# Deeper pipelining of the pair products (more rounded buffers, rounding further ahead, lagged low parts) and set-up scratch laid over the moments buffer

A Trainium2 kernel in raw Bass, reviewed for correctness before it was run.

## The reference

~~~python
import numpy as np
import jax
import jax.numpy as jnp
def _softmax(x, axis=-1):
    return jax.nn.softmax(x, axis=axis)
def _gelu(x):
    return jax.nn.gelu(x, approximate=True)
def _silu(x):
    return jax.nn.silu(x)
def _sigmoid(x):
    return jax.nn.sigmoid(x)
def _layernorm(x, axis=-1, eps=1e-05):
    m = jnp.mean(x, axis=axis, keepdims=True)
    v = jnp.var(x, axis=axis, keepdims=True)
    return (x - m) / jnp.sqrt(v + eps)
def _scatter_add(tgt, idx, src, axis=0):
    return tgt.at[idx].add(src)
def _segment_sum(src, seg, n):
    return jax.ops.segment_sum(src, seg, n)
kernel_name = 'mk_dlrm_tower_d1_rec_r8_c3a659'
def setup_inputs(seed: int=0):
    np.random.seed(seed)
    _w = jnp.asarray
    def _rec_inputs():
        import jax
        import jax.numpy as jnp
        _tk = jax.random.key(seed)
        dense_ctx = jax.random.normal(jax.random.fold_in(_tk, 190), (2048, 16), jnp.float32)
        ids = jnp.stack([jax.random.randint(jax.random.fold_in(_tk, 200 + f), (2048,), 0, v, jnp.int32) for f, v in enumerate([1000, 1250, 12500, 12500, 125000, 125000, 1000, 1000, 1000, 125000, 125000, 1250, 1000, 12500, 1250, 1250, 12500, 1000, 1250, 125000, 1250, 1000, 125000, 1000, 125000, 1000, 1250, 1000, 1250, 1250, 1000, 12500, 125000, 1250, 125000, 1250, 1250, 1000, 1250])], axis=1)
        tbl_0 = 0.05 * jax.random.normal(jax.random.fold_in(_tk, 500 + 0), (1000, 16), jnp.float32)
        tbl_1 = 0.05 * jax.random.normal(jax.random.fold_in(_tk, 500 + 1), (1250, 16), jnp.float32)
        tbl_2 = 0.05 * jax.random.normal(jax.random.fold_in(_tk, 500 + 2), (12500, 16), jnp.float32)
        tbl_3 = 0.05 * jax.random.normal(jax.random.fold_in(_tk, 500 + 3), (12500, 16), jnp.float32)
        tbl_4 = 0.05 * jax.random.normal(jax.random.fold_in(_tk, 500 + 4), (125000, 16), jnp.float32)
        tbl_5 = 0.05 * jax.random.normal(jax.random.fold_in(_tk, 500 + 5), (125000, 16), jnp.float32)
        tbl_6 = 0.05 * jax.random.normal(jax.random.fold_in(_tk, 500 + 6), (1000, 16), jnp.float32)
        tbl_7 = 0.05 * jax.random.normal(jax.random.fold_in(_tk, 500 + 7), (1000, 16), jnp.float32)
        tbl_8 = 0.05 * jax.random.normal(jax.random.fold_in(_tk, 500 + 8), (1000, 16), jnp.float32)
        tbl_9 = 0.05 * jax.random.normal(jax.random.fold_in(_tk, 500 + 9), (125000, 16), jnp.float32)
        tbl_10 = 0.05 * jax.random.normal(jax.random.fold_in(_tk, 500 + 10), (125000, 16), jnp.float32)
        tbl_11 = 0.05 * jax.random.normal(jax.random.fold_in(_tk, 500 + 11), (1250, 16), jnp.float32)
        tbl_12 = 0.05 * jax.random.normal(jax.random.fold_in(_tk, 500 + 12), (1000, 16), jnp.float32)
        tbl_13 = 0.05 * jax.random.normal(jax.random.fold_in(_tk, 500 + 13), (12500, 16), jnp.float32)
        tbl_14 = 0.05 * jax.random.normal(jax.random.fold_in(_tk, 500 + 14), (1250, 16), jnp.float32)
        tbl_15 = 0.05 * jax.random.normal(jax.random.fold_in(_tk, 500 + 15), (1250, 16), jnp.float32)
        tbl_16 = 0.05 * jax.random.normal(jax.random.fold_in(_tk, 500 + 16), (12500, 16), jnp.float32)
        tbl_17 = 0.05 * jax.random.normal(jax.random.fold_in(_tk, 500 + 17), (1000, 16), jnp.float32)
        tbl_18 = 0.05 * jax.random.normal(jax.random.fold_in(_tk, 500 + 18), (1250, 16), jnp.float32)
        tbl_19 = 0.05 * jax.random.normal(jax.random.fold_in(_tk, 500 + 19), (125000, 16), jnp.float32)
        tbl_20 = 0.05 * jax.random.normal(jax.random.fold_in(_tk, 500 + 20), (1250, 16), jnp.float32)
        tbl_21 = 0.05 * jax.random.normal(jax.random.fold_in(_tk, 500 + 21), (1000, 16), jnp.float32)
        tbl_22 = 0.05 * jax.random.normal(jax.random.fold_in(_tk, 500 + 22), (125000, 16), jnp.float32)
        tbl_23 = 0.05 * jax.random.normal(jax.random.fold_in(_tk, 500 + 23), (1000, 16), jnp.float32)
        tbl_24 = 0.05 * jax.random.normal(jax.random.fold_in(_tk, 500 + 24), (125000, 16), jnp.float32)
        tbl_25 = 0.05 * jax.random.normal(jax.random.fold_in(_tk, 500 + 25), (1000, 16), jnp.float32)
        tbl_26 = 0.05 * jax.random.normal(jax.random.fold_in(_tk, 500 + 26), (1250, 16), jnp.float32)
        tbl_27 = 0.05 * jax.random.normal(jax.random.fold_in(_tk, 500 + 27), (1000, 16), jnp.float32)
        tbl_28 = 0.05 * jax.random.normal(jax.random.fold_in(_tk, 500 + 28), (1250, 16), jnp.float32)
        tbl_29 = 0.05 * jax.random.normal(jax.random.fold_in(_tk, 500 + 29), (1250, 16), jnp.float32)
        tbl_30 = 0.05 * jax.random.normal(jax.random.fold_in(_tk, 500 + 30), (1000, 16), jnp.float32)
        tbl_31 = 0.05 * jax.random.normal(jax.random.fold_in(_tk, 500 + 31), (12500, 16), jnp.float32)
        tbl_32 = 0.05 * jax.random.normal(jax.random.fold_in(_tk, 500 + 32), (125000, 16), jnp.float32)
        tbl_33 = 0.05 * jax.random.normal(jax.random.fold_in(_tk, 500 + 33), (1250, 16), jnp.float32)
        tbl_34 = 0.05 * jax.random.normal(jax.random.fold_in(_tk, 500 + 34), (125000, 16), jnp.float32)
        tbl_35 = 0.05 * jax.random.normal(jax.random.fold_in(_tk, 500 + 35), (1250, 16), jnp.float32)
        tbl_36 = 0.05 * jax.random.normal(jax.random.fold_in(_tk, 500 + 36), (1250, 16), jnp.float32)
        tbl_37 = 0.05 * jax.random.normal(jax.random.fold_in(_tk, 500 + 37), (1000, 16), jnp.float32)
        tbl_38 = 0.05 * jax.random.normal(jax.random.fold_in(_tk, 500 + 38), (1250, 16), jnp.float32)
        _rk = jax.random.fold_in(_tk, 7)
        W_top1 = 0.0606339 * jax.random.normal(jax.random.fold_in(_tk, 801), (272, 512), jnp.float32)
        W_top2 = 0.0441942 * jax.random.normal(jax.random.fold_in(_tk, 802), (512, 256), jnp.float32)
        W_top3 = 0.0625 * jax.random.normal(jax.random.fold_in(_tk, 803), (256, 1), jnp.float32)
        b_top1 = jnp.zeros((512,), jnp.float32)
        b_top2 = jnp.zeros((256,), jnp.float32)
        return (dense_ctx, ids, tbl_0, tbl_1, tbl_2, tbl_3, tbl_4, tbl_5, tbl_6, tbl_7, tbl_8, tbl_9, tbl_10, tbl_11, tbl_12, tbl_13, tbl_14, tbl_15, tbl_16, tbl_17, tbl_18, tbl_19, tbl_20, tbl_21, tbl_22, tbl_23, tbl_24, tbl_25, tbl_26, tbl_27, tbl_28, tbl_29, tbl_30, tbl_31, tbl_32, tbl_33, tbl_34, tbl_35, tbl_36, tbl_37, tbl_38, W_top1, b_top1, W_top2, b_top2, W_top3)
    dense_ctx, ids, tbl_0, tbl_1, tbl_2, tbl_3, tbl_4, tbl_5, tbl_6, tbl_7, tbl_8, tbl_9, tbl_10, tbl_11, tbl_12, tbl_13, tbl_14, tbl_15, tbl_16, tbl_17, tbl_18, tbl_19, tbl_20, tbl_21, tbl_22, tbl_23, tbl_24, tbl_25, tbl_26, tbl_27, tbl_28, tbl_29, tbl_30, tbl_31, tbl_32, tbl_33, tbl_34, tbl_35, tbl_36, tbl_37, tbl_38, W_top1, b_top1, W_top2, b_top2, W_top3 = _rec_inputs()
    def _L0_rec_setup():
        import jax, jax.numpy as jnp
        import numpy as np
        B, M0, D = (256, 39, 16)
        CIN_SIZE = [128, 128]
        def _cin(inputs, weights):
            X0 = inputs
            Xi = inputs
            res = []
            for W in weights:
                mi = Xi.shape[1]
                z = jnp.einsum('bmd,bnd->bdmn', X0, Xi)
                z = z.reshape(z.shape[0], z.shape[1], M0 * mi)
                Xi = jnp.einsum('bdp,po->bod', z, W)
                res.append(Xi)
            res = jnp.concatenate(res, axis=1)
            return jnp.sum(res, axis=-1)
        key = jax.random.key(seed)
        k1, k2, k3 = jax.random.split(key, 3)
        inputs = jax.random.normal(k1, (B, M0, D), dtype=jnp.float32)
        W0 = jax.random.normal(k2, (M0 * M0, CIN_SIZE[0]), dtype=jnp.float32) * 0.05
        W1 = jax.random.normal(k3, (M0 * CIN_SIZE[0], CIN_SIZE[1]), dtype=jnp.float32) * 0.05
        return {'inputs': inputs, 'W0': W0, 'W1': W1}
    _L0_rec_all = _L0_rec_setup()
    _L0_rec_in = {k: v for k, v in _L0_rec_all.items() if k in ('W0', 'W1')}
    del _L0_rec_all
    return {'dense_ctx': dense_ctx, 'ids': ids, 'tbl_0': tbl_0, 'tbl_1': tbl_1, 'tbl_2': tbl_2, 'tbl_3': tbl_3, 'tbl_4': tbl_4, 'tbl_5': tbl_5, 'tbl_6': tbl_6, 'tbl_7': tbl_7, 'tbl_8': tbl_8, 'tbl_9': tbl_9, 'tbl_10': tbl_10, 'tbl_11': tbl_11, 'tbl_12': tbl_12, 'tbl_13': tbl_13, 'tbl_14': tbl_14, 'tbl_15': tbl_15, 'tbl_16': tbl_16, 'tbl_17': tbl_17, 'tbl_18': tbl_18, 'tbl_19': tbl_19, 'tbl_20': tbl_20, 'tbl_21': tbl_21, 'tbl_22': tbl_22, 'tbl_23': tbl_23, 'tbl_24': tbl_24, 'tbl_25': tbl_25, 'tbl_26': tbl_26, 'tbl_27': tbl_27, 'tbl_28': tbl_28, 'tbl_29': tbl_29, 'tbl_30': tbl_30, 'tbl_31': tbl_31, 'tbl_32': tbl_32, 'tbl_33': tbl_33, 'tbl_34': tbl_34, 'tbl_35': tbl_35, 'tbl_36': tbl_36, 'tbl_37': tbl_37, 'tbl_38': tbl_38, 'W_top1': W_top1, 'b_top1': b_top1, 'W_top2': W_top2, 'b_top2': b_top2, 'W_top3': W_top3, 'L0_rec_W0': _L0_rec_in['W0'], 'L0_rec_W1': _L0_rec_in['W1']}
def reference(dense_ctx, ids, tbl_0, tbl_1, tbl_2, tbl_3, tbl_4, tbl_5, tbl_6, tbl_7, tbl_8, tbl_9, tbl_10, tbl_11, tbl_12, tbl_13, tbl_14, tbl_15, tbl_16, tbl_17, tbl_18, tbl_19, tbl_20, tbl_21, tbl_22, tbl_23, tbl_24, tbl_25, tbl_26, tbl_27, tbl_28, tbl_29, tbl_30, tbl_31, tbl_32, tbl_33, tbl_34, tbl_35, tbl_36, tbl_37, tbl_38, W_top1, b_top1, W_top2, b_top2, W_top3, L0_rec_W0, L0_rec_W1):
    import jax
    import jax.numpy as jnp
    def _L0_rec_ref(inputs, W0, W1):
        import jax, jax.numpy as jnp
        import numpy as np
        B, M0, D = (256, 39, 16)
        CIN_SIZE = [128, 128]
        def _cin(inputs, weights):
            X0 = inputs
            Xi = inputs
            res = []
            for W in weights:
                mi = Xi.shape[1]
                z = jnp.einsum('bmd,bnd->bdmn', X0, Xi)
                z = z.reshape(z.shape[0], z.shape[1], M0 * mi)
                Xi = jnp.einsum('bdp,po->bod', z, W)
                res.append(Xi)
            res = jnp.concatenate(res, axis=1)
            return jnp.sum(res, axis=-1)
        return _cin(inputs, [W0, W1])
    e = jnp.stack([tbl_0[ids[:, 0]], tbl_1[ids[:, 1]], tbl_2[ids[:, 2]], tbl_3[ids[:, 3]], tbl_4[ids[:, 4]], tbl_5[ids[:, 5]], tbl_6[ids[:, 6]], tbl_7[ids[:, 7]], tbl_8[ids[:, 8]], tbl_9[ids[:, 9]], tbl_10[ids[:, 10]], tbl_11[ids[:, 11]], tbl_12[ids[:, 12]], tbl_13[ids[:, 13]], tbl_14[ids[:, 14]], tbl_15[ids[:, 15]], tbl_16[ids[:, 16]], tbl_17[ids[:, 17]], tbl_18[ids[:, 18]], tbl_19[ids[:, 19]], tbl_20[ids[:, 20]], tbl_21[ids[:, 21]], tbl_22[ids[:, 22]], tbl_23[ids[:, 23]], tbl_24[ids[:, 24]], tbl_25[ids[:, 25]], tbl_26[ids[:, 26]], tbl_27[ids[:, 27]], tbl_28[ids[:, 28]], tbl_29[ids[:, 29]], tbl_30[ids[:, 30]], tbl_31[ids[:, 31]], tbl_32[ids[:, 32]], tbl_33[ids[:, 33]], tbl_34[ids[:, 34]], tbl_35[ids[:, 35]], tbl_36[ids[:, 36]], tbl_37[ids[:, 37]], tbl_38[ids[:, 38]]], axis=1)
    z = _L0_rec_ref(e, L0_rec_W0, L0_rec_W1)
    z = z.reshape(z.shape[0], -1)
    h = jnp.concatenate([z, dense_ctx], axis=1)
    h = jnp.maximum(h @ W_top1 + b_top1, 0.0)
    h = jnp.maximum(h @ W_top2 + b_top2, 0.0)
    y = h @ W_top3
    return y
_drawn_inputs = setup_inputs
def setup_inputs(seed=0):
    import zlib
    import numpy as np
    out = dict(_drawn_inputs(seed))
    spreads = {'b_top1': (0.0, 0.1), 'b_top2': (0.0, 0.1)}
    factors = {'tbl_0': 4.73,
     'tbl_1': 5.096,
     'tbl_2': 4.778,
     'tbl_3': 4.89,
     'tbl_4': 5.072,
     'tbl_5': 5.033,
     'tbl_6': 4.721,
     'tbl_7': 4.87,
     'tbl_8': 4.947,
     'tbl_9': 4.482,
     'tbl_10': 5.142,
     'tbl_11': 4.948,
     'tbl_12': 4.611,
     'tbl_13': 4.404,
     'tbl_14': 4.701,
     'tbl_15': 4.867,
     'tbl_16': 5.071,
     'tbl_17': 4.909,
     'tbl_18': 5.043,
     'tbl_19': 5.257,
     'tbl_20': 4.966,
     'tbl_21': 4.949,
     'tbl_22': 4.85,
     'tbl_23': 4.776,
     'tbl_24': 4.554,
     'tbl_25': 4.54,
     'tbl_26': 5.05,
     'tbl_27': 5.105,
     'tbl_28': 4.838,
     'tbl_29': 4.625,
     'tbl_30': 5.026,
     'tbl_31': 4.465,
     'tbl_32': 4.956,
     'tbl_33': 4.819,
     'tbl_34': 4.756,
     'tbl_35': 4.885,
     'tbl_36': 4.896,
     'tbl_37': 4.903,
     'tbl_38': 5.258,
     'L0_rec_W1': 5.119}
    for name, (base, spread) in spreads.items():
        noise = np.random.default_rng([zlib.crc32(name.encode()), seed]).standard_normal(out[name].shape)
        drawn = base * np.exp(spread * noise) if base else spread * noise
        out[name] = jnp.asarray(drawn.astype(out[name].dtype))
    for name, factor in factors.items():
        out[name] = (out[name] * factor).astype(out[name].dtype)
    return out
~~~

## The kernel before

This version passed the check below.

~~~python
import numpy as np
import concourse.bass as bass
from concourse import mybir
from contextlib import ExitStack
F32, F32R, BF16, I32 = mybir.dt.float32, mybir.dt.float32r, mybir.dt.bfloat16, mybir.dt.int32
ACT, ALU = mybir.ActivationFunctionType, mybir.AluOpType
BATCH, FIELDS, DIM = 2048, 39, 16
OUT = 128
DENSE, HID1, HID2 = 16, 512, 256
P = 128
TILE = 128
SUPER = 256
CHUNK = 32
COLS = CHUNK * DIM
N_SUPER = BATCH // SUPER
CHUNKS = SUPER // CHUNK
TILE_CHUNKS = TILE // CHUNK
PARTS = 3
ROWS = PARTS * FIELDS
ROTATIONS = ((0, 1, 6, 31, 0), (0, 2, 12, 23, 13), (0, 3, 7, 22))
SLOTS = 5
SLOT_DMAS = [16 * sum(u < len(r) for r in ROTATIONS) for u in range(SLOTS)]
SLOT_PAIRS = ((0, 1), (0, 2), (1, 2), (0, 3), (1, 3), (2, 3), (0, 4))
GROUPS = len(SLOT_PAIRS)
LAST_ROWS = 2 * FIELDS
SUBS = COLS // P
SUB_SAMPLES = P // DIM
MOMENTS = FIELDS + 1
TURN = DIM // 2
Z_BUFS = 4
HIGH_AHEAD = 2
MOMENTS_AT = 3
CIN2_STEP = -(-FIELDS // (GROUPS * (TILE_CHUNKS - 1)))
GATHERED = FIELDS * 16
def split_chunk(k, start):
    return k % TILE_CHUNKS == (2 if start and k < TILE_CHUNKS else 1)
def shared_uses(k, start, last):
    at = k % TILE_CHUNKS
    if start and k < TILE_CHUNKS:
        uses = {2: [(0, "base"), (2, "diag")], 3: [(0, "turn0"), (2, "turn1"), (4, "base"), (5, "diag")]}.get(at)
    else:
        uses = {2: [(0, "base"), (2, "diag"), (4, "turn0"), (6, "turn1")], 3: [(1, "base"), (3, "diag")]}.get(at)
    uses = uses or [(0, "base"), (2, "diag")]
    if last and k == CHUNKS - 1:
        uses = [u for u in uses if u[1] != "base"]
    if last and k >= TILE_CHUNKS:
        uses = [u for u in uses if "turn" not in u[1]]
    return uses
def group_rows(g):
    return ROWS if g < GROUPS - 1 else LAST_ROWS
def tower(nc, dense_t, ids, tables, pair_w, w1, w_top1a, w_top1b, b_top1, w_top2, b_top2, w_top3,
          select_const, ident_const, mask_const, out):
    ctx = ExitStack()
    with ctx:
        def sb(name, shape, dt=F32):
            return ctx.enter_context(nc.sbuf_tensor(name, shape, dt))
        def sem(name):
            return ctx.enter_context(nc.semaphore(name))
        pair_raw = sb("pair_raw", [ROWS, GROUPS, 2, OUT])
        w0_sb = sb("w0_sb", [ROWS, GROUPS, OUT])
        w0_high = sb("w0_high", [ROWS, GROUPS, OUT], F32R)
        w0_low = sb("w0_low", [ROWS, GROUPS, OUT], F32R)
        w1_sb = sb("w1_sb", [OUT, FIELDS, OUT])
        top1a_sb = sb("top1a_sb", [P, 2, HID1])
        top1b_sb = sb("top1b_sb", [DENSE, HID1])
        top2_sb = sb("top2_sb", [P, HID1 // P, HID2])
        top3_sb = sb("top3_sb", [P, HID2 // P])
        bias1_sb = sb("bias1_sb", [P, HID1 // P])
        bias2_sb = sb("bias2_sb", [P, HID2 // P])
        dense_sb = sb("dense_sb", [DENSE, BATCH])
        select_raw = sb("select_raw", [ROWS, ROWS])
        select_sb = sb("select_sb", [ROWS, ROWS], BF16)
        ident_raw = sb("ident_raw", [P, P])
        ident_sb = sb("ident_sb", [P, P], BF16)
        ident_f32 = ident_raw
        mask_sb = sb("mask_sb", [P, SUB_SAMPLES])
        ids_sb = sb("ids_sb", [P, 2 * N_SUPER + 2, FIELDS], I32)
        idx_sb = sb("idx_sb", [P, 2, 2, FIELDS], I32)
        emb = sb("emb", [P, 2, 2, FIELDS * DIM])
        rest = sb("rest", [P, FIELDS * DIM])
        parts = sb("parts", [P, PARTS, FIELDS * DIM], BF16)
        cols = sb("cols", [ROWS, 2, TILE * DIM], BF16)
        slots = sb("slots", [ROWS, 2, SLOTS, COLS])
        pairs = sb("pairs", [ROWS, Z_BUFS, COLS])
        pairs_high = sb("pairs_high", [ROWS, Z_BUFS, COLS], F32R)
        pairs_low = sb("pairs_low", [ROWS, Z_BUFS, COLS], F32R)
        x1_turned = sb("x1_turned", [OUT, COLS])
        x1_sb = sb("x1_sb", [P, 2, SUBS * OUT])
        diag = sb("diag", [P, 2, SUBS, SUB_SAMPLES, MOMENTS])
        moments = sb("moments", [OUT, 2, MOMENTS, TILE])
        res_sb = sb("res_sb", [P, 2, SUPER])
        hid1_sb = sb("hid1_sb", [P, HID1 // P, SUPER])
        hid2_sb = sb("hid2_sb", [P, HID2 // P, SUPER])
        y_sb = sb("y_sb", [1, SUPER])
        waited = sb("waited", [1, 2])
        cin1_ps = [ctx.enter_context(nc.psum_tensor(f"cin1_ps{i}", [OUT, COLS], F32)) for i in range(2)]
        x1_ps = ctx.enter_context(nc.psum_tensor("x1_ps", [P, SUBS * OUT], F32))
        cin2_ps = ctx.enter_context(nc.psum_tensor("cin2_ps", [OUT, TILE], F32))
        mom_ps = [ctx.enter_context(nc.psum_tensor(f"mom_ps{i}", [P, 512], F32)) for i in range(2)]
        misc_ps = ctx.enter_context(nc.psum_tensor("misc_ps", [P, 512], F32))
        top_ps = ctx.enter_context(nc.psum_tensor("top_ps", [P, 2, SUPER], F32))
        turn_ps = misc_ps[:, :].bitcast(BF16).rearrange("p (d b) -> p d b", b=TILE)
        MOM = SUB_SAMPLES * MOMENTS
        ids_loaded, idx_ready = sem("ids_loaded"), sem("idx_ready")
        gathered = [sem(f"gathered{t}") for t in range(2)]
        sel_loaded, pair_loaded, w1_loaded, top_loaded = (
            sem("sel_loaded"), sem("pair_loaded"), sem("w1_loaded"), sem("top_loaded"))
        waited_ready = sem("waited_ready")
        const_ready, ones_ready, w0_ready = sem("const_ready"), sem("ones_ready"), sem("w0_ready")
        high_done, rest_done, middle_done, split_done = (
            sem("high_done"), sem("rest_done"), sem("middle_done"), sem("split_done"))
        turned, cols_done = sem("turned"), sem("cols_done")
        base_sel, base_done = sem("base_sel"), sem("base_done")
        slot_loaded = [[sem(f"slot_loaded{b}_{u}") for u in range(SLOTS)] for b in range(2)]
        pairs_done, pairs_used = sem("pairs_done"), sem("pairs_used")
        pairs_rounded, pairs_split = sem("pairs_rounded"), sem("pairs_split")
        cin1_done, x1_turn, x1_done = sem("cin1_done"), sem("x1_turn"), sem("x1_done")
        diag_sel, diag_done = sem("diag_sel"), sem("diag_done")
        mom_sum, mom_done = sem("mom_sum"), sem("mom_done")
        cin2_sum, res_done = sem("cin2_sum"), sem("res_done")
        hid1_sum, hid1_done = sem("hid1_sum"), sem("hid1_done")
        hid2_sum, hid2_done = sem("hid2_sum"), sem("hid2_done")
        y_sum, y_done, y_stored = sem("y_sum"), sem("y_done"), sem("y_stored")
        def at_least(eng, semaphore, value):
            if not isinstance(value, int) or value > 0:
                eng.wait_ge(semaphore, value)
        def over_superblocks(eng, one):
            one(0)
            with eng.Fori(1, N_SUPER - 1) as sb_i:
                one(sb_i)
            one(N_SUPER - 1)
        def is_last(s):
            return isinstance(s, int) and s == N_SUPER - 1
        block = ctx.enter_context(nc.Block())
        @block.sync
        def _(sp):
            def rotate(c, k):
                sp.wait_ge(base_done, c + 1)
                b = k % 2
                for u in range(1, SLOTS):
                    for j in range(PARTS):
                        if u < len(ROTATIONS[j]):
                            r = ROTATIONS[j][u]
                            sp.dma_start(slots[j * FIELDS:(j + 1) * FIELDS, b, u, :],
                                         slots[r:r + FIELDS, b, 0, :]).then_inc(slot_loaded[b][u], 16)
            sp.dma_start(ids_sb[:, :, :], ids).then_inc(ids_loaded, 16)
            sp.dma_start(select_raw[:, :], select_const).then_inc(sel_loaded, 16)
            sp.dma_start(ident_raw[:, :], ident_const).then_inc(sel_loaded, 16)
            sp.dma_start(mask_sb[:, :], mask_const).then_inc(sel_loaded, 16)
            sp.dma_start(pair_raw[:, :, :, :], pair_w).then_inc(pair_loaded, 16)
            sp.dma_start(w1_sb[:, :, :], w1).then_inc(w1_loaded, 16)
            for dst, src in ((top1a_sb, w_top1a), (top1b_sb, w_top1b), (top2_sb, w_top2),
                             (top3_sb, w_top3), (bias1_sb, b_top1), (bias2_sb, b_top2),
                             (dense_sb, dense_t)):
                sp.dma_start(dst.ap(), src).then_inc(top_loaded, 16)
            def store_y(s):
                at_least(sp, y_done, s + 1)
                sp.dma_start(out[bass.ds(s * SUPER, SUPER), :].rearrange("b o -> o b"),
                             y_sb[:, :]).then_inc(y_stored, 16)
            rotate(0, 0)
            def superblock(s):
                start = isinstance(s, int) and s == 0
                for k in range(CHUNKS):
                    if not (is_last(s) and k == CHUNKS - 1):
                        rotate(CHUNKS * s + k + 1, (k + 1) % CHUNKS)
                    if k == CHUNKS - 1 and not start:
                        store_y(s - 1)
            over_superblocks(sp, superblock)
            store_y(N_SUPER - 1)
            sp.wait_ge(y_stored, 16 * N_SUPER)
        @block.gpsimd
        def _(pool):
            nc.gpsimd.memset(diag[:, 0], 0.0).then_inc(ones_ready, 1)
            nc.gpsimd.memset(diag[:, 1], 0.0).then_inc(ones_ready, 1)
            def superblock(s, b):
                for t in range(2):
                    for f in range(FIELDS):
                        pool.indirect_dma_start(
                            out=emb[:, b, t, f * DIM:(f + 1) * DIM], out_offset=None, in_=tables[f],
                            in_offset=bass.IndirectOffsetOnAxis(ap=idx_sb[:, b, t, f:f + 1], axis=0),
                        ).then_inc(gathered[t], 16)
            def before_next(s):
                for t in range(2):
                    pool.wait_ge(gathered[t], GATHERED * (s + 1))
                pool.wait_ge(idx_ready, s + 2)
                at_least(pool, rest_done, 2 * s)
                pool.wait_ge(waited_ready, s + 1)
                nc.gpsimd.tensor_tensor(waited[:, 1:2], waited[:, 0:1], waited[:, 0:1], ALU.add).then_inc(waited_ready, 1)
            nc.gpsimd.memset(waited[:, :], 0.0).then_inc(waited_ready, 1)
            pool.wait_ge(waited_ready, 1)
            pool.wait_ge(idx_ready, 1)
            superblock(0, 0)
            before_next(0)
            with pool.Fori(0, N_SUPER // 2 - 1) as pair:
                superblock(2 * pair + 1, 1)
                before_next(2 * pair + 1)
                superblock(2 * pair + 2, 0)
                before_next(2 * pair + 2)
            superblock(N_SUPER - 1, 1)
        @block.scalar
        def _(act):
            act.wait_ge(sel_loaded, 48)
            nc.scalar.copy(select_sb[:, :], select_raw[:, :]).then_inc(const_ready, 1)
            nc.scalar.copy(ident_sb[:, :], ident_raw[:, :]).then_inc(const_ready, 1)
            def high_part(s, t):
                act.wait_ge(gathered[t], GATHERED * (s + 1))
                at_least(act, turned, 2 * (2 * s + t))
                nc.scalar.copy(parts[:, 0, :], emb[:, s % 2, t, :]).then_inc(high_done, 1)
            def middle_part(s, t):
                act.wait_ge(rest_done, 2 * s + t + 1)
                nc.scalar.copy(parts[:, 1, :], rest[:, :]).then_inc(middle_done, 1)
            def store_cols(s, t, half):
                act.wait_ge(turned, 2 * (2 * s + t) + half + 1)
                dst = cols[:, t, :].rearrange("p (b d) -> p b d", d=DIM)[:, :, half * TURN:(half + 1) * TURN]
                nc.scalar.copy(dst, turn_ps[:ROWS].rearrange("p d b -> p b d")).then_inc(cols_done, 1)
            def store_base(c, k):
                act.wait_ge(base_sel, c + 1)
                at_least(act, pairs_done, GROUPS * (c - 1))
                nc.scalar.copy(slots[:, k % 2, 0, :], misc_ps[:ROWS, :]).then_inc(base_done, 1)
            def round_pairs(c, k, g):
                n, r, b = GROUPS * c + g, group_rows(g), (GROUPS * k + g) % Z_BUFS
                act.wait_ge(pairs_done, n + 1)
                at_least(act, pairs_used, n + 1 - Z_BUFS)
                nc.scalar.copy(pairs_high[:r, b, :], pairs[:r, b, :]).then_inc(pairs_rounded, 1)
            def store_cin1(c, k):
                act.wait_ge(pairs_used, GROUPS * (c + 1))
                at_least(act, x1_turn, c)
                nc.scalar.copy(x1_turned[:, :], cin1_ps[k % 2][:, :]).then_inc(cin1_done, 1)
            def store_x1(c, k):
                act.wait_ge(x1_turn, c + 1)
                at_least(act, mom_sum, SUBS * (c - 1))
                nc.scalar.copy(x1_sb[:, k % 2, :], x1_ps[:, :]).then_inc(x1_done, 1)
            def store_moments(c, k, j):
                act.wait_ge(mom_sum, SUBS * c + j + 1)
                first = (k % TILE_CHUNKS * SUBS + j) * SUB_SAMPLES
                nc.scalar.copy(moments[:, k // TILE_CHUNKS, :, first:first + SUB_SAMPLES],
                               mom_ps[j % 2][:, :MOM].rearrange("p (b m) -> p m b", m=MOMENTS)).then_inc(mom_done, 1)
            def store_results(s, t):
                act.wait_ge(cin2_sum, 2 * s + t + 1)
                at_t = slice(t * TILE, (t + 1) * TILE)
                nc.scalar.copy(res_sb[:, 0, at_t], moments[:, t, FIELDS, :]).then_inc(res_done, 1)
                nc.scalar.copy(res_sb[:, 1, at_t], cin2_ps[:, :]).then_inc(res_done, 1)
            def hidden1(s, half):
                act.wait_ge(hid1_sum, 2 * s + half + 1)
                for j in range(2):
                    o = 2 * half + j
                    nc.scalar.activation(hid1_sb[:, o, :], top_ps[:, j, :], ACT.Relu,
                                         bias=bias1_sb[:, o:o + 1]).then_inc(hid1_done, 1)
            def hidden2(s):
                act.wait_ge(hid2_sum, s + 1)
                for j in range(HID2 // P):
                    nc.scalar.activation(hid2_sb[:, j, :], top_ps[:, j, :], ACT.Relu,
                                         bias=bias2_sb[:, j:j + 1]).then_inc(hid2_done, 1)
            def store_result(s):
                act.wait_ge(y_sum, s + 1)
                at_least(act, y_stored, 16 * s)
                nc.scalar.copy(y_sb[:, :], top_ps[0:1, 0, :]).then_inc(y_done, 1)
            TOP_STEPS = [lambda s: hidden1(s, 0), lambda s: hidden1(s, 1), hidden2, store_result]
            def superblock(s):
                first = isinstance(s, int) and s == 0
                for k in range(CHUNKS):
                    c = CHUNKS * s + k
                    before = not (first and k == 0)
                    split = split_chunk(k, first) and not (is_last(s) and k >= TILE_CHUNKS)
                    t = (k // TILE_CHUNKS + 1) % 2
                    s_t = s if t else s + 1
                    uses = dict(shared_uses(k, first, is_last(s)))
                    k1 = (k - 1) % CHUNKS
                    if before:
                        store_cin1(c - 1, k1)
                    for g in range(GROUPS):
                        ka, ga = divmod(GROUPS * k + g + HIGH_AHEAD, GROUPS)
                        if not (is_last(s) and ka == CHUNKS):
                            round_pairs(CHUNKS * s + ka, ka, ga)
                        if g == 1 and before:
                            store_x1(c - 1, k1)
                        use = uses.get(g)
                        if use == "base":
                            store_base(c + 1, k + 1)
                        elif use in ("turn0", "turn1"):
                            store_cols(s_t, t, int(use[-1]))
                        if g >= MOMENTS_AT and before:
                            store_moments(c - 1, k1, g - MOMENTS_AT)
                        if split and g == 2:
                            high_part(s_t, t)
                        if split and g == 4:
                            middle_part(s_t, t)
                    if k == TILE_CHUNKS - 1 and not first:
                        store_results(s - 1, 1)
                    if k == 2 * TILE_CHUNKS - 1:
                        store_results(s, 0)
                    if not first and k >= TILE_CHUNKS:
                        TOP_STEPS[k - TILE_CHUNKS](s - 1)
            high_part(0, 0)
            middle_part(0, 0)
            store_cols(0, 0, 0)
            store_cols(0, 0, 1)
            store_base(0, 0)
            act.wait_ge(w0_ready, 1)
            nc.scalar.copy(w0_high[:, :, :], w0_sb[:, :, :]).then_inc(w0_ready, 1)
            for g in range(HIGH_AHEAD):
                round_pairs(0, 0, g)
            act.wait_ge(top_loaded, 7 * 16)
            over_superblocks(act, superblock)
            c = N_SUPER * CHUNKS - 1
            store_cin1(c, CHUNKS - 1)
            store_x1(c, CHUNKS - 1)
            for j in range(SUBS):
                store_moments(c, CHUNKS - 1, j)
            store_results(N_SUPER - 1, 1)
            for step in TOP_STEPS:
                step(N_SUPER - 1)
        @block.vector
        def _(dve):
            def rest_part(s, t):
                dve.wait_ge(high_done, 2 * s + t + 1)
                nc.vector.tensor_tensor(rest[:, :], emb[:, s % 2, t, :], parts[:, 0, :], ALU.subtract).then_inc(rest_done, 1)
            def low_part(s, t):
                dve.wait_ge(middle_done, 2 * s + t + 1)
                nc.vector.tensor_tensor(parts[:, 2, :], rest[:, :], parts[:, 1, :], ALU.subtract).then_inc(split_done, 1)
            def multiply(s, k, g):
                c = CHUNKS * s + k
                n, nk = GROUPS * c + g, GROUPS * k + g
                a, b = SLOT_PAIRS[g]
                if g == 0:
                    dve.wait_ge(base_done, c + 1)
                if a == 0:
                    dve.wait_ge(slot_loaded[k % 2][b], SLOT_DMAS[b] * (CHUNKS // 2 * s + k // 2 + 1))
                at_least(dve, pairs_split, n + 1 - Z_BUFS)
                r = group_rows(g)
                nc.vector.tensor_tensor(pairs[:r, nk % Z_BUFS, :], slots[:r, k % 2, a, :], slots[:r, k % 2, b, :],
                                        ALU.mult).then_inc(pairs_done, 1)
            def low_pairs(c, k, g):
                n, r, b = GROUPS * c + g, group_rows(g), (GROUPS * k + g) % Z_BUFS
                dve.wait_ge(pairs_rounded, n + 1)
                at_least(dve, pairs_used, n + 1 - Z_BUFS)
                nc.vector.tensor_tensor(pairs_low[:r, b, :], pairs[:r, b, :], pairs_high[:r, b, :].bitcast(F32),
                                        ALU.subtract).then_inc(pairs_split, 1)
            def fill_diagonal(c, k):
                dve.wait_ge(diag_sel, c + 1)
                at_least(dve, mom_sum, SUBS * (c - 1))
                fields = misc_ps[:, :SUBS * FIELDS].rearrange("p (j m) -> p j m", m=FIELDS)
                shape = [P, SUBS, SUB_SAMPLES, FIELDS]
                nc.vector.tensor_tensor(
                    diag[:, k % 2, :, :, 0:FIELDS], fields.unsqueeze(2).to_broadcast(shape),
                    mask_sb[:, :].unsqueeze(1).unsqueeze(3).to_broadcast(shape), ALU.mult,
                ).then_inc(diag_done, 1)
            def take_indices(s, b):
                nc.vector.tensor_copy(idx_sb[:, b], ids_sb[:, bass.ds(2 * s, 2), :]).then_inc(idx_ready, 1)
            dve.wait_ge(ids_loaded, 16)
            take_indices(0, 0)
            take_indices(1, 1)
            dve.wait_ge(ones_ready, 2)
            dve.wait_ge(sel_loaded, 48)
            for b in range(2):
                nc.vector.tensor_copy(diag[:, b, :, :, FIELDS],
                                      mask_sb[:, :].unsqueeze(1).to_broadcast([P, SUBS, SUB_SAMPLES])).then_inc(ones_ready, 1)
            rest_part(0, 0)
            low_part(0, 0)
            dve.wait_ge(pair_loaded, 16)
            nc.vector.tensor_tensor(w0_sb[:, :, :], pair_raw[:, :, 0, :], pair_raw[:, :, 1, :], ALU.add).then_inc(w0_ready, 1)
            dve.wait_ge(w0_ready, 2)
            nc.vector.tensor_tensor(w0_low[:, :, :], w0_sb[:, :, :], w0_high[:, :, :].bitcast(F32),
                                    ALU.subtract).then_inc(w0_ready, 1)
            def superblock(s):
                first = isinstance(s, int) and s == 0
                for k in range(CHUNKS):
                    split = split_chunk(k, first) and not (is_last(s) and k >= TILE_CHUNKS)
                    t = (k // TILE_CHUNKS + 1) % 2
                    s_t = s if t else s + 1
                    c = CHUNKS * s + k
                    for g in range(GROUPS):
                        multiply(s, k, g)
                        if g:
                            low_pairs(c, k, g - 1)
                        elif not (first and k == 0):
                            low_pairs(c - 1, (k - 1) % CHUNKS, GROUPS - 1)
                        if split and g == 5:
                            rest_part(s_t, t)
                    fill_diagonal(c, k)
                    if split:
                        low_part(s_t, t)
                    if k == 3 and not is_last(s):
                        for tile in range(2):
                            dve.wait_ge(gathered[tile], GATHERED * (s + 1))
                        take_indices(s + 2, s % 2)
            over_superblocks(dve, superblock)
            low_pairs(N_SUPER * CHUNKS - 1, CHUNKS - 1, GROUPS - 1)
        @block.tensor
        def _(pe):
            mm = nc.tensor.matmul
            def turn(s, t, half):
                pe.wait_ge(split_done, 2 * s + t + 1)
                by_dim = parts[:, :, :].rearrange("p a (m d) -> p d (a m)", d=DIM)
                for i in range(TURN):
                    last = nc.tensor.transpose(turn_ps[:ROWS, i, :], by_dim[:, half * TURN + i, :], ident_sb[:, :])
                last.then_inc(turned, 1)
            def column_range(k):
                first = k % TILE_CHUNKS * COLS
                return cols[:, k // TILE_CHUNKS % 2, first:first + COLS]
            def select_base(c, k):
                mm(misc_ps[:ROWS, :], select_sb[:, :], column_range(k),
                   start=True, stop=True).then_inc(base_sel, 1)
            def select_diagonal(k):
                for j in range(SUBS):
                    last = mm(misc_ps[:, j * FIELDS:(j + 1) * FIELDS], column_range(k)[:, j * P:(j + 1) * P],
                              select_sb[:, 0:FIELDS], start=True, stop=True)
                last.then_inc(diag_sel, 1)
            def cin1(c, k, g):
                r, b = group_rows(g), (GROUPS * k + g) % Z_BUFS
                pe.wait_ge(pairs_split, GROUPS * c + g + 1)
                if g == 0:
                    at_least(pe, cin1_done, c - 1)
                for weights, products in ((w0_high, pairs_high), (w0_low, pairs_high), (w0_high, pairs_low)):
                    last = mm(cin1_ps[k % 2][:, :], weights[:r, g, :], products[:r, b, :],
                              start=(g == 0 and weights is w0_high and products is pairs_high),
                              stop=(g == GROUPS - 1 and products is pairs_low))
                last.then_inc(pairs_used, 1)
            def turn_x1(c):
                pe.wait_ge(cin1_done, c + 1)
                at_least(pe, x1_done, c)
                for j in range(SUBS):
                    last = nc.tensor.transpose(x1_ps[:, j * OUT:(j + 1) * OUT], x1_turned[:, j * P:(j + 1) * P],
                                               ident_f32[:, :])
                last.then_inc(x1_turn, 1)
            def sum_moments(c, k, j):
                if j == 0:
                    pe.wait_ge(x1_done, c + 1)
                    pe.wait_ge(diag_done, c + 1)
                at_least(pe, mom_done, SUBS * c + j - 1)
                mm(mom_ps[j % 2][:, :MOM], x1_sb[:, k % 2, j * OUT:(j + 1) * OUT], diag[:, k % 2, j, :, :],
                   start=True, stop=True).then_inc(mom_sum, 1)
            def cin2(s, t, fields):
                for m in fields:
                    if m == 0:
                        pe.wait_ge(mom_done, SUBS * TILE_CHUNKS * (2 * s + t + 1))
                        at_least(pe, res_done, 2 * (2 * s + t))
                    last = mm(cin2_ps[:, :], w1_sb[:, m, :], moments[:, t, m, :], start=(m == 0), stop=(m == FIELDS - 1))
                    if m == FIELDS - 1:
                        last.then_inc(cin2_sum, 1)
            def hidden1(s, half):
                if half:
                    pe.wait_ge(hid1_done, 4 * s + 2)
                else:
                    pe.wait_ge(res_done, 4 * (s + 1))
                    at_least(pe, y_done, s)
                for j in range(2):
                    o = (2 * half + j) * P
                    for i in range(2):
                        mm(top_ps[:, j, :], top1a_sb[:, i, o:o + P], res_sb[:, i, :], start=(i == 0), stop=False)
                    last = mm(top_ps[:, j, :], top1b_sb[:, o:o + P], dense_sb[:, bass.ds(s * SUPER, SUPER)],
                              start=False, stop=True)
                last.then_inc(hid1_sum, 1)
            def hidden2(s):
                pe.wait_ge(hid1_done, 4 * (s + 1))
                for j in range(HID2 // P):
                    for i in range(HID1 // P):
                        last = mm(top_ps[:, j, :], top2_sb[:, i, j * P:(j + 1) * P], hid1_sb[:, i, :],
                                  start=(i == 0), stop=(i == HID1 // P - 1))
                last.then_inc(hid2_sum, 1)
            def result(s):
                pe.wait_ge(hid2_done, 2 * (s + 1))
                for i in range(HID2 // P):
                    last = mm(top_ps[0:1, 0, :], top3_sb[:, i:i + 1], hid2_sb[:, i, :],
                              start=(i == 0), stop=(i == HID2 // P - 1))
                last.then_inc(y_sum, 1)
            TOP_STEPS = [lambda s: hidden1(s, 0), lambda s: hidden1(s, 1), hidden2, result]
            pe.wait_ge(const_ready, 2)
            turn(0, 0, 0)
            pe.wait_ge(cols_done, 1)
            turn(0, 0, 1)
            pe.wait_ge(cols_done, 2)
            select_base(0, 0)
            pe.wait_ge(w0_ready, 3)
            pe.wait_ge(ones_ready, 4)
            pe.wait_ge(w1_loaded, 16)
            pe.wait_ge(top_loaded, 7 * 16)
            def shared_use(s, k, use):
                first, last = isinstance(s, int) and s == 0, is_last(s)
                uses = [u for _, u in shared_uses(k, first, last)]
                c, t = CHUNKS * s + k, (k // TILE_CHUNKS + 1) % 2
                s_t = s if t else s + 1
                if use != uses[0]:
                    prior, kp = uses[uses.index(use) - 1], k
                elif first and k == 0:
                    prior, kp = "base", -1
                else:
                    prior, kp = shared_uses((k - 1) % CHUNKS, first, last and k > 0)[-1][1], k - 1
                if prior == "base":
                    pe.wait_ge(base_done, c - k + kp + 2)
                elif prior == "diag":
                    pe.wait_ge(diag_done, c - k + kp + 1)
                else:
                    tiles = 2 * s + k // TILE_CHUNKS + (1 if kp // TILE_CHUNKS == k // TILE_CHUNKS else 0)
                    pe.wait_ge(cols_done, 2 * tiles + int(prior[-1]) + 1)
                if use == "base":
                    if (k + 1) % TILE_CHUNKS == 0:
                        pe.wait_ge(cols_done, 2 * (2 * s + (k + 1) // TILE_CHUNKS + 1))
                    select_base(c + 1, (k + 1) % CHUNKS)
                elif use == "diag":
                    select_diagonal(k)
                else:
                    turn(s_t, t, int(use[-1]))
            def superblock(s):
                first = isinstance(s, int) and s == 0
                for k in range(CHUNKS):
                    c = CHUNKS * s + k
                    before = not (first and k == 0)
                    uses = dict(shared_uses(k, first, is_last(s)))
                    for g in range(GROUPS):
                        if g in uses:
                            shared_use(s, k, uses[g])
                        cin1(c, k, g)
                        if g == 1 and before:
                            turn_x1(c - 1)
                        if g >= MOMENTS_AT and before:
                            sum_moments(c - 1, (k - 1) % CHUNKS, g - MOMENTS_AT)
                        slot = (k % TILE_CHUNKS - 1) * GROUPS + g
                        if slot >= 0 and not (first and k < TILE_CHUNKS):
                            fields = range(slot * CIN2_STEP, min(FIELDS, (slot + 1) * CIN2_STEP))
                            if k < TILE_CHUNKS:
                                cin2(s - 1, 1, fields)
                            else:
                                cin2(s, 0, fields)
                    if not first and k >= TILE_CHUNKS:
                        TOP_STEPS[k - TILE_CHUNKS](s - 1)
            over_superblocks(pe, superblock)
            c = N_SUPER * CHUNKS - 1
            turn_x1(c)
            for j in range(SUBS):
                sum_moments(c, CHUNKS - 1, j)
            cin2(N_SUPER - 1, 1, range(FIELDS))
            for step in TOP_STEPS:
                step(N_SUPER - 1)
def select_constant():
    rows = np.arange(ROWS) % FIELDS
    return (rows[:, None] == rows[None, :]).astype(np.float32)
def pair_rows():
    j, m = np.divmod(np.arange(ROWS), FIELDS)
    turn = np.array([[r[u] if u < len(r) else -1 for u in range(SLOTS)] for r in ROTATIONS])
    a, b = np.array(SLOT_PAIRS).T
    x, y = ((m[:, None] + turn[j][:, i]) % FIELDS for i in (a, b))
    return x * FIELDS + y, y * FIELDS + x, x == y, (turn[j][:, a] < 0) | (turn[j][:, b] < 0)
def kernel(**inputs):
    import concourse.bacc as bacc
    from concourse.bass_utils import run_bass_kernel_spmd
    a = {k: np.ascontiguousarray(v) for k, v in inputs.items()}
    w0, rows = a["L0_rec_W0"], pair_rows()
    pair_w = np.stack([w0[rows[0]], w0[rows[1]]], axis=2)
    pair_w[rows[2], 1] = 0
    pair_w[rows[3]] = 0
    arrays = {
        "dense_t": a["dense_ctx"].T,
        "ids": np.pad(a["ids"], ((0, SUPER), (0, 0))).reshape(-1, TILE, FIELDS).transpose(1, 0, 2),
        **{f"tbl_{f}": a[f"tbl_{f}"] for f in range(FIELDS)},
        "pair_w": pair_w,
        "w1": a["L0_rec_W1"].reshape(FIELDS, OUT, OUT).transpose(1, 0, 2),
        "w_top1a": a["W_top1"][:2 * P].reshape(2, P, HID1).transpose(1, 0, 2),
        "w_top1b": a["W_top1"][2 * P:],
        "b_top1": a["b_top1"].reshape(HID1 // P, P).T,
        "w_top2": a["W_top2"].reshape(HID1 // P, P, HID2).transpose(1, 0, 2),
        "b_top2": a["b_top2"].reshape(HID2 // P, P).T,
        "w_top3": a["W_top3"][:, 0].reshape(HID2 // P, P).T,
        "select_const": select_constant(),
        "ident_const": np.eye(P, dtype=np.float32),
        "mask_const": (np.arange(P)[:, None] // DIM == np.arange(SUB_SAMPLES)).astype(np.float32),
    }
    arrays = {f"in_{k}": np.ascontiguousarray(v) for k, v in arrays.items()}
    nc = bacc.Bacc("TRN2", target_bir_lowering=False, num_devices=1)
    ap = {k[3:]: nc.dram_tensor(k, v.shape, mybir.dt.from_np(v.dtype), kind="ExternalInput").ap()
          for k, v in arrays.items()}
    out = nc.dram_tensor("out_y", (BATCH, 1), F32, kind="ExternalOutput").ap()
    tower(nc, ap["dense_t"], ap["ids"], [ap[f"tbl_{f}"] for f in range(FIELDS)], ap["pair_w"], ap["w1"],
          ap["w_top1a"], ap["w_top1b"], ap["b_top1"], ap["w_top2"], ap["b_top2"], ap["w_top3"],
          ap["select_const"], ap["ident_const"], ap["mask_const"], out)
    r = run_bass_kernel_spmd(nc, [arrays], core_ids=[0])
    return r.results[0]["out_y"]
~~~

## The change

The change loosens the loop between the Vector, Scalar and Tensor engines around the pair products. The rounded high and low parts get seven buffers, Scalar rounds four groups ahead of the Tensor engine, and Vector forms each low part two groups after its product. The x1 turn-around moves one group later to fit the new rhythm. To pay for the extra SBUF, the set-up tensors `pair_raw` and `w0_sb` become views of the first half of `moments`, which is not needed until the first moments are stored.

~~~diff
--- before.py
+++ after.py
@@ -26,11 +26,14 @@
 SUBS = COLS // P
 SUB_SAMPLES = P // DIM
 MOMENTS = FIELDS + 1
 TURN = DIM // 2
-Z_BUFS = 4
-HIGH_AHEAD = 2
+PAIR_BUFS = 4
+Z_BUFS = 7
+HIGH_AHEAD = 4
+LOW_LAG = 2
 MOMENTS_AT = 3
+TURN_X1_AT = 2
 CIN2_STEP = -(-FIELDS // (GROUPS * (TILE_CHUNKS - 1)))
 GATHERED = FIELDS * 16
 def split_chunk(k, start):
     return k % TILE_CHUNKS == (2 if start and k < TILE_CHUNKS else 1)
@@ -55,10 +58,8 @@
         def sb(name, shape, dt=F32):
             return ctx.enter_context(nc.sbuf_tensor(name, shape, dt))
         def sem(name):
             return ctx.enter_context(nc.semaphore(name))
-        pair_raw = sb("pair_raw", [ROWS, GROUPS, 2, OUT])
-        w0_sb = sb("w0_sb", [ROWS, GROUPS, OUT])
         w0_high = sb("w0_high", [ROWS, GROUPS, OUT], F32R)
         w0_low = sb("w0_low", [ROWS, GROUPS, OUT], F32R)
         w1_sb = sb("w1_sb", [OUT, FIELDS, OUT])
         top1a_sb = sb("top1a_sb", [P, 2, HID1])
@@ -80,9 +81,9 @@
         rest = sb("rest", [P, FIELDS * DIM])
         parts = sb("parts", [P, PARTS, FIELDS * DIM], BF16)
         cols = sb("cols", [ROWS, 2, TILE * DIM], BF16)
         slots = sb("slots", [ROWS, 2, SLOTS, COLS])
-        pairs = sb("pairs", [ROWS, Z_BUFS, COLS])
+        pairs = sb("pairs", [ROWS, PAIR_BUFS, COLS])
         pairs_high = sb("pairs_high", [ROWS, Z_BUFS, COLS], F32R)
         pairs_low = sb("pairs_low", [ROWS, Z_BUFS, COLS], F32R)
         x1_turned = sb("x1_turned", [OUT, COLS])
         x1_sb = sb("x1_sb", [P, 2, SUBS * OUT])
@@ -92,8 +93,11 @@
         hid1_sb = sb("hid1_sb", [P, HID1 // P, SUPER])
         hid2_sb = sb("hid2_sb", [P, HID2 // P, SUPER])
         y_sb = sb("y_sb", [1, SUPER])
         waited = sb("waited", [1, 2])
+        scratch = moments[:ROWS, 0].rearrange("p m b -> p (m b)")
+        pair_raw = scratch[:, :GROUPS * 2 * OUT].rearrange("p (g x o) -> p g x o", g=GROUPS, x=2)
+        w0_sb = scratch[:, GROUPS * 2 * OUT:GROUPS * 3 * OUT].rearrange("p (g o) -> p g o", g=GROUPS)
         cin1_ps = [ctx.enter_context(nc.psum_tensor(f"cin1_ps{i}", [OUT, COLS], F32)) for i in range(2)]
         x1_ps = ctx.enter_context(nc.psum_tensor("x1_ps", [P, SUBS * OUT], F32))
         cin2_ps = ctx.enter_context(nc.psum_tensor("cin2_ps", [OUT, TILE], F32))
         mom_ps = [ctx.enter_context(nc.psum_tensor(f"mom_ps{i}", [P, 512], F32)) for i in range(2)]
@@ -217,12 +221,12 @@
                 act.wait_ge(base_sel, c + 1)
                 at_least(act, pairs_done, GROUPS * (c - 1))
                 nc.scalar.copy(slots[:, k % 2, 0, :], misc_ps[:ROWS, :]).then_inc(base_done, 1)
             def round_pairs(c, k, g):
-                n, r, b = GROUPS * c + g, group_rows(g), (GROUPS * k + g) % Z_BUFS
+                n, r, b, bp = GROUPS * c + g, group_rows(g), (GROUPS * k + g) % Z_BUFS, (GROUPS * k + g) % PAIR_BUFS
                 act.wait_ge(pairs_done, n + 1)
                 at_least(act, pairs_used, n + 1 - Z_BUFS)
-                nc.scalar.copy(pairs_high[:r, b, :], pairs[:r, b, :]).then_inc(pairs_rounded, 1)
+                nc.scalar.copy(pairs_high[:r, b, :], pairs[:r, bp, :]).then_inc(pairs_rounded, 1)
             def store_cin1(c, k):
                 act.wait_ge(pairs_used, GROUPS * (c + 1))
                 at_least(act, x1_turn, c)
                 nc.scalar.copy(x1_turned[:, :], cin1_ps[k % 2][:, :]).then_inc(cin1_done, 1)
@@ -265,15 +269,15 @@
                     t = (k // TILE_CHUNKS + 1) % 2
                     s_t = s if t else s + 1
                     uses = dict(shared_uses(k, first, is_last(s)))
                     k1 = (k - 1) % CHUNKS
-                    if before:
-                        store_cin1(c - 1, k1)
                     for g in range(GROUPS):
                         ka, ga = divmod(GROUPS * k + g + HIGH_AHEAD, GROUPS)
                         if not (is_last(s) and ka == CHUNKS):
                             round_pairs(CHUNKS * s + ka, ka, ga)
-                        if g == 1 and before:
+                        if g == 0 and before:
+                            store_cin1(c - 1, k1)
+                        if g == TURN_X1_AT and before:
                             store_x1(c - 1, k1)
                         use = uses.get(g)
                         if use == "base":
                             store_base(c + 1, k + 1)
@@ -325,17 +329,17 @@
                 if g == 0:
                     dve.wait_ge(base_done, c + 1)
                 if a == 0:
                     dve.wait_ge(slot_loaded[k % 2][b], SLOT_DMAS[b] * (CHUNKS // 2 * s + k // 2 + 1))
-                at_least(dve, pairs_split, n + 1 - Z_BUFS)
+                at_least(dve, pairs_split, n + 1 - PAIR_BUFS)
                 r = group_rows(g)
-                nc.vector.tensor_tensor(pairs[:r, nk % Z_BUFS, :], slots[:r, k % 2, a, :], slots[:r, k % 2, b, :],
+                nc.vector.tensor_tensor(pairs[:r, nk % PAIR_BUFS, :], slots[:r, k % 2, a, :], slots[:r, k % 2, b, :],
                                         ALU.mult).then_inc(pairs_done, 1)
             def low_pairs(c, k, g):
-                n, r, b = GROUPS * c + g, group_rows(g), (GROUPS * k + g) % Z_BUFS
+                n, r, b, bp = GROUPS * c + g, group_rows(g), (GROUPS * k + g) % Z_BUFS, (GROUPS * k + g) % PAIR_BUFS
                 dve.wait_ge(pairs_rounded, n + 1)
                 at_least(dve, pairs_used, n + 1 - Z_BUFS)
-                nc.vector.tensor_tensor(pairs_low[:r, b, :], pairs[:r, b, :], pairs_high[:r, b, :].bitcast(F32),
+                nc.vector.tensor_tensor(pairs_low[:r, b, :], pairs[:r, bp, :], pairs_high[:r, b, :].bitcast(F32),
                                         ALU.subtract).then_inc(pairs_split, 1)
             def fill_diagonal(c, k):
                 dve.wait_ge(diag_sel, c + 1)
                 at_least(dve, mom_sum, SUBS * (c - 1))
@@ -370,12 +374,12 @@
                     s_t = s if t else s + 1
                     c = CHUNKS * s + k
                     for g in range(GROUPS):
                         multiply(s, k, g)
-                        if g:
-                            low_pairs(c, k, g - 1)
+                        if g >= LOW_LAG:
+                            low_pairs(c, k, g - LOW_LAG)
                         elif not (first and k == 0):
-                            low_pairs(c - 1, (k - 1) % CHUNKS, GROUPS - 1)
+                            low_pairs(c - 1, (k - 1) % CHUNKS, GROUPS + g - LOW_LAG)
                         if split and g == 5:
                             rest_part(s_t, t)
                     fill_diagonal(c, k)
                     if split:
@@ -384,9 +388,10 @@
                         for tile in range(2):
                             dve.wait_ge(gathered[tile], GATHERED * (s + 1))
                         take_indices(s + 2, s % 2)
             over_superblocks(dve, superblock)
-            low_pairs(N_SUPER * CHUNKS - 1, CHUNKS - 1, GROUPS - 1)
+            for g in range(GROUPS - LOW_LAG, GROUPS):
+                low_pairs(N_SUPER * CHUNKS - 1, CHUNKS - 1, g)
         @block.tensor
         def _(pe):
             mm = nc.tensor.matmul
             def turn(s, t, half):
@@ -510,9 +515,9 @@
                     for g in range(GROUPS):
                         if g in uses:
                             shared_use(s, k, uses[g])
                         cin1(c, k, g)
-                        if g == 1 and before:
+                        if g == TURN_X1_AT and before:
                             turn_x1(c - 1)
                         if g >= MOMENTS_AT and before:
                             sum_moments(c - 1, (k - 1) % CHUNKS, g - MOMENTS_AT)
                         slot = (k % TILE_CHUNKS - 1) * GROUPS + g
~~~

## The check

The check is the build for the chip, then a run in the instruction-level simulator with its race detector on. The run must end, and the outputs must be finite and agree with the reference within bounds. The ways it can end:

A. it passes
B. a data race: two accesses to the same memory (SBUF, PSUM or DRAM) that nothing orders, a PSUM bank conflict among them
C. a semaphore race: a wait that different increments can meet, or an increment or clear that is not ordered with a wait and can change what the wait sees
D. deadlock or hang: instructions wait on each other for ever, whether the build finds the cycle, the simulator stops, or the run times out
E. NaN or inf turns up in an output or on the way
F. wrong values: finite, but they differ from the reference by more than the check allows
G. a read of memory that was never written or still holds another tile's data, or an access out of bounds
H. the build refuses the kernel: no space, an operand or instruction that the hardware rules do not allow, or a check of the builder such as low-precision accumulation
I. the chip stops the program with an error

## The review, before the run

**Space and aliasing.** The two rounded buffers grow by 12288 B per partition and the aliasing returns 10752 B. The total is about 199 kB of roughly 208 KiB usable, so it fits. The scratch needs 7·3·128 = 2688 of the 40·128 = 5120 elements of `moments[:ROWS, 0]`. The first write of moments is `store_moments(0, 0, 0)`, which waits on `mom_sum`. The Tensor engine raises `mom_sum` only after `pe.wait_ge(w0_ready, 3)`. That count needs the add, the `w0_high` copy and the `w0_low` subtract all finished, so the alias is ordered.

**Buffer indices.** 56 products per superblock is a multiple of both 7 and 4, so the static indices agree across trips.
- `pairs`: `multiply` n waits `pairs_split >= n-3`, so `low_pairs(n-4)` is done, and that waited for its rounding. Safe.
- `pairs_high` and `pairs_low`: both writers wait `pairs_used >= n-6`, so the matmuls of n-7 are done. Safe.
- `low_pairs` order: g = 0 and 1 handle groups 5 and 6 of the chunk before, and the tail handles the last two. Each n appears once, in order.
- `cin1_ps`, `x1_turned` and `x1_ps` keep their waits. Moving `store_cin1` behind one rounding makes no cycle, since that rounding needs only `multiply(c, 4)` and, through `pairs_used`, matmuls that `store_cin1` waits for itself.

**Engine order with `HIGH_AHEAD = 4`.** This deserves the least trust. At group g Scalar first runs `round_pairs` for product 7k+g+4, which waits for that product. Only afterwards does it do the other work of group g. Anything Vector needs from Scalar before that product must therefore come earlier in Scalar's stream.

*Split chunk.* In superblock 0, `split_chunk(2, True)` is true.
- Scalar at k=2, g=2 computes 14+2+4 = 20, so it calls `round_pairs(2, 2, 6)` and blocks on `act.wait_ge(pairs_done, n + 1)` with value 21.
- The line `if split and g == 2: high_part(s_t, t)` stands after it in the same iteration.
- Vector at k=2, g=5 issues product 19, so `pairs_done` becomes 20. It then issues `low_pairs(2, 2, 3)` and enters `rest_part(0, 1)`.
- `rest_part(0, 1)` waits `high_done >= 2`. Only the preamble's `high_part(0, 0)` has run, so the count is 1.
- Product 20, `multiply(0, 2, 6)`, comes after `rest_part` in Vector's order.

Scalar waits for product 20 and Vector waits for `high_part`. Each one's release lies behind the other's wait. No other instruction increments `pairs_done` or `high_done`. With the old lead of 2, Scalar at g=2 rounded group 4, which Vector had already multiplied. The same cycle exists in the k%4 == 1 chunks later.

*Base selection.* A second cycle waits at k=3 of superblock 0, where `shared_uses` puts `(4, "base")`.
- Scalar at g=3 rounds product 28, which is (4, 0). Its multiply waits `base_done >= 5`.
- The fifth `base_done` comes from `store_base(4, 4)` at Scalar's g=4, which is behind that wait. The old lead reached product 28 at g=5.
- In the other chunks the base is at g=0 or 1, before the g=3 rounding, so they are fine.

**Before the stall.** Chunks 0 and 1 run. The preamble rounds products 0 to 3, and Vector can reach them because `low_pairs(0)` and `low_pairs(1)` need only roundings already issued. `fill_diagonal(0)` gets its `diag_sel` from the Tensor engine at g=2. No race or unwritten read shows there. The arithmetic is unchanged, so numerics are not a concern.

Chances: A 2%, B 2%, C 1%, D 93%, E 0.5%, F 0.5%, G 0.5%, H 0.5%, I 0%.

Forecast: D

## The result

The version deadlocked.

~~~text
DeadlockException: Deadlock detected!
simulate(): machine quiescent with 6 timeline(s) still parked — deadlock:
  core 0 I-114: parked on SemWait { wait: SyncWait { sync_type: semaphore, id: 119, ant_name: Some("base_done"), wait_mode: sem_ge_imm, wait_value: Some(5), wait_reg: None }, receive_overhead_ns: 0 }
  core 0 I-1471: parked on SemWait { wait: SyncWait { sync_type: semaphore, id: 130, ant_name: Some("pairs_done"), wait_mode: sem_ge_imm, wait_value: Some(21), wait_reg: None }, receive_overhead_ns: 4 }
  core 0 I-2907: parked on SemWait { wait: SyncWait { sync_type: semaphore, id: 112, ant_name: Some("high_done"), wait_mode: sem_ge_imm, wait_value: Some(2), wait_reg: None }, receive_overhead_ns: 7 }
  core 0 I-2909: parked on DeviceAcquire { device: Engine { engine: DVE, component: WAIT_STAGE }, role: OTHER, parts: DeviceParts { mask: 65535, mode: 0 } }
  core 0 I-4336: parked on SemWait { wait: SyncWait { sync_type: semaphore, id: 136, ant_name: Some("x1_done"), wait_mode: sem_ge_imm, wait_value: Some(2), wait_reg: None }, receive_overhead_ns: 12 }
  core 0 I-6189: parked on SemWait { wait: SyncWait { sync_type: semaphore, id: 101, ant_name: Some("idx_ready"), wait_mode: sem_ge_reg, wait_value: None, wait_reg: Some("Pool_tmp_884") }, receive_overhead_ns: 8 }
  Core 0: ACT waits for DVE, DVE waits for ACT.
  The program has branches, so an instruction said to be still to come may never run.
  Core 0: ACT is stuck at I-1471 (EventSemaphore, just before kernel.py:228): pairs_done (Sem130) is 20 and must be >= 21. DVE I-2910 (TensorTensor, kernel.py:335) would add 1, but comes 2 instructions after I-2907, where DVE is stuck; 147 more instructions would add to it.
  Core 0: DVE is stuck at I-2907 (TensorTensor, kernel.py:321): high_done (Sem112) is 1 and must be >= 2. ACT I-1477 (TensorCopy, kernel.py:212) would add 1, but comes 4 instructions after I-1471, where ACT is stuck; 4 more instructions would add to it.
  Core 0: SP is stuck at I-114 (DMACopy, kernel.py:148): base_done (Sem119) is 4 and must be >= 5. ACT I-1529 (TensorCopy, kernel.py:223) would add 1, but comes 36 instructions after I-1471, where ACT is stuck; 19 more instructions would add to it.
  Core 0: PE is stuck at I-4336 (EventSemaphore, just before kernel.py:436): x1_done (Sem136) is 1 and must be >= 2. ACT I-1474 (TensorCopy, kernel.py:236) would add 1, but comes 2 instructions after I-1471, where ACT is stuck; 22 more instructions would add to it.
[cut]
~~~

## The repair

A later version passed the same check. Against the failing version:

~~~diff
--- before.py
+++ after.py
@@ -40,7 +40,7 @@
 def shared_uses(k, start, last):
     at = k % TILE_CHUNKS
     if start and k < TILE_CHUNKS:
-        uses = {2: [(0, "base"), (2, "diag")], 3: [(0, "turn0"), (2, "turn1"), (4, "base"), (5, "diag")]}.get(at)
+        uses = {2: [(0, "base"), (2, "diag")], 3: [(0, "turn0"), (1, "turn1"), (2, "base"), (4, "diag")]}.get(at)
     else:
         uses = {2: [(0, "base"), (2, "diag"), (4, "turn0"), (6, "turn1")], 3: [(1, "base"), (3, "diag")]}.get(at)
     uses = uses or [(0, "base"), (2, "diag")]
@@ -285,9 +285,9 @@
                             store_cols(s_t, t, int(use[-1]))
                         if g >= MOMENTS_AT and before:
                             store_moments(c - 1, k1, g - MOMENTS_AT)
-                        if split and g == 2:
+                        if split and g == 0:
                             high_part(s_t, t)
-                        if split and g == 4:
+                        if split and g == 3:
                             middle_part(s_t, t)
                     if k == TILE_CHUNKS - 1 and not first:
                         store_results(s - 1, 1)
@@ -369,7 +369,8 @@
             def superblock(s):
                 first = isinstance(s, int) and s == 0
                 for k in range(CHUNKS):
-                    split = split_chunk(k, first) and not (is_last(s) and k >= TILE_CHUNKS)
+                    split, split_end = (split_chunk(kk, first) and not (is_last(s) and k >= TILE_CHUNKS)
+                                        for kk in (k, k - 1))
                     t = (k // TILE_CHUNKS + 1) % 2
                     s_t = s if t else s + 1
                     c = CHUNKS * s + k
@@ -381,9 +382,9 @@
                             low_pairs(c - 1, (k - 1) % CHUNKS, GROUPS + g - LOW_LAG)
                         if split and g == 5:
                             rest_part(s_t, t)
+                        if split_end and g == 1:
+                            low_part(s_t, t)
                     fill_diagonal(c, k)
-                    if split:
-                        low_part(s_t, t)
                     if k == 3 and not is_last(s):
                         for tile in range(2):
                             dve.wait_ge(gathered[tile], GATHERED * (s + 1))
~~~

## Which parts matter

Each of these was run through the same check:

- only the part of the repair at lines 43 to 43 (from `uses = {2: [(0, "base"), (2, "diag")], 3: [(0, "turn0"), (2, "turn1"),`) of the failing version: deadlocked, as before
- only the part of the repair at lines 288 to 290 (from `if split and g == 2:`) of the failing version: deadlocked, as before
- only the part of the repair at lines 372 to 372 (from `split = split_chunk(k, first) and not (is_last(s) and k >= TILE_CHUNKS`) of the failing version: deadlocked, as before
- the repair without its part at lines 43 to 43 (from `uses = {2: [(0, "base"), (2, "diag")], 3: [(0, "turn0"), (2, "turn1"),`) of the failing version: deadlocked, as before
- the repair without its part at lines 288 to 290 (from `if split and g == 2:`) of the failing version: deadlocked, as before
- the repair without its part at lines 384 to 386 (from `fill_diagonal(c, k)`) of the failing version: deadlocked, as before

## Why

**Cause.** `HIGH_AHEAD` went from 2 to 4, but the Scalar work that Vector waits for kept its old group numbers. At group g of chunk k, Scalar first rounds product 7k + g + 4, which waits for that product. The rest of group g's Scalar work comes behind that wait.

**The cycle reported.** Code order in superblock 0, chunk 2:

- Scalar, g=2: `round_pairs` for product 14 + 2 + 4 = 20, then `store_x1`, then `high_part(0, 1)`.
- Vector: product 19 (g=5), `low_pairs` for product 17, `rest_part(0, 1)`, then product 20 (g=6).

Scalar waits for `pairs_done` >= 21, which Vector raises only behind `rest_part`. Vector waits in `rest_part` for `high_done` >= 2, which Scalar raises only behind the rounding.

The tool prints these values: `pairs_done (Sem130) is 20 and must be >= 21` and `high_done (Sem112) is 1 and must be >= 2`. `store_base(4, 4)` would also wait for 21. However, the tool places the wait at kernel.py:228, while the copy that raises `base_done` is at kernel.py:223. The stuck wait is therefore the rounding.

SP, PE and Pool wait behind these two engines. PE, for example, needs the `store_x1` that stands behind the blocked rounding.

With a lead of 2, Scalar rounded product 18 at that place, and Vector had issued it already.

**Two more cycles of the same kind lie behind it:**

- *Low part.* In Scalar's order, the rounding of product 21 (k=2, g=3) precedes `middle_part` (g=4). In Vector's order, `low_part(0, 1)` at the end of chunk 2 precedes product 21. Vector waits for `middle_done`, and Scalar waits for product 21.
- *Base.* In Scalar's order at k=3, the rounding of product 28 (g=3) precedes `store_base(4, 4)` (g=4). Product 28 waits for `base_done` >= 5, which only that `store_base` supplies.

**The repair.** It cures the fault. No wait is dropped; each release moves ahead of the wait that depended on it.

- `if split and g == 0:` puts `high_part` behind nothing later than product 18, which Vector issues before `rest_part`.
- `middle_part` at g=3 stands behind product 21. `low_part` moves to g=1 of the next chunk, behind products 21 and 22.
- Line 43 puts the base at g=2, ahead of the rounding at g=3. The second turn moves to g=1 because this base needs both halves of the turned columns.

The runs show that each of these three parts is needed. Leaving out line 43, lines 288 to 290, or the move of `low_part` (the part at lines 384 to 386) still deadlocked. Line 43 alone and lines 288 to 290 alone also deadlocked. Line 372 alone changes no order: it only computes `split_end` for the moved call.

**Not involved.** The repair leaves the scratch over `moments`, `PAIR_BUFS`, `Z_BUFS`, `LOW_LAG` and `TURN_X1_AT` as they were, and that version passed.

**Not settled.** The partial runs do not print where they stopped, so matching each to a cycle is by trace. Lines 288 to 290 were run as one part: by trace `middle_part` could have stayed at g=4 once `low_part` had moved (not run). Line 43 was also run as one part, and moving `diag` from g=5 to g=4 looks unnecessary by trace (not run). Going back to `HIGH_AHEAD = 2` in the failing version was not run.

## On a chip

The kernel would hang on a chip too: the cycle is made of semaphore waits in the program's own order, and no timing can break it. The Trainium skill's PSUM page calls the Scalar and Vector queues strict FIFO, and its page on debugging hangs names an unsatisfiable set of semaphore waits as a usual cause. No chip run is shown.

## The review in hindsight

The review was right in letter and in place. The deciding step was to fix Scalar's order inside one group and put a number on it: "Scalar at k=2, g=2 computes 14+2+4 = 20". It then found `rest_part` ahead of product 20 in Vector's order. The two semaphore values it gave, 20 against 21 and 1 against 2, are the ones the tool printed. The second cycle it named, through `store_base(4, 4)`, fits the repair of line 43 and the run without that line.

There is one real gap. The review stated the general rule, "Anything Vector needs from Scalar before that product must therefore come earlier in Scalar's stream", but applied it to only two of the three handovers concerned. `low_part` at the end of the chunk waits for `middle_part`, which Scalar reaches at g=4, behind the rounding of product 21. Vector issues product 21 only after that `low_part`. Moving `high_part` and the base alone would have left this cycle, as the run without lines 384 to 386 bears out. Listing every wait of Vector on `high_done`, `middle_done` and `base_done` against the lead of 4 would have shown it.

## What to carry to other kernels

When one engine is made to run further ahead, a wait that stands in front of a step's other work now asks for later work, and that other work is held behind it. List each thing the other engine needs from it, and check that each is issued before the first wait on work lying behind that need. Do this with numbers in every special chunk, since start-up schedules place work differently. After finding one cycle, go on through the remaining handovers: here the tool reported one, and the partial repairs still deadlocked.
